# A change to a kernel

A Trainium2 kernel in raw Bass. Each change is traced through the code before it is run; then its result is given, and at the end why.

## The inputs

From the reference program:

~~~python
kernel_name = 'mk_hybrid_d2_jaxref_r8_120c12'
~~~

The reference program's inputs, by name, type and shape:

~~~text
L0_attn_a_x: float32 [16, 256, 128]
L0_attn_a_conv1_w: float32 [512, 1, 5]
L0_attn_a_conv1_b: float32 [512]
L0_attn_a_conv2_w: float32 [128, 4, 5]
L0_attn_a_conv2_b: float32 [128]
L0_attn_a_ln0_g: float32 [128]
L0_attn_a_ln0_b: float32 [128]
L0_attn_a_Wq: float32 [4, 128, 128]
L0_attn_a_bq: float32 [4, 128]
L0_attn_a_Wk: float32 [4, 128, 128]
L0_attn_a_bk: float32 [4, 128]
L0_attn_a_Wv: float32 [4, 128, 128]
L0_attn_a_bv: float32 [4, 128]
L0_attn_a_lnA_g: float32 [4, 128]
L0_attn_a_lnA_b: float32 [4, 128]
L0_attn_a_W1: float32 [128, 512]
L0_attn_a_b1: float32 [512]
L0_attn_a_W2: float32 [512, 128]
L0_attn_a_b2: float32 [128]
L0_attn_a_ln2_g: float32 [128]
L0_attn_a_ln2_b: float32 [128]
L0_attn_b_w_qkv: float32 [384, 128]
L0_attn_b_w_proj: float32 [128, 128]
L0_ffn_router_w: float32 [8, 128]
L0_ffn_router_b: float32 [8]
L0_ffn_expert_w: float32 [8, 128, 128]
L0_ffn_expert_b: float32 [8, 128]
L1_attn_a_Wqkv: float32 [128, 384]
L1_attn_a_bqkv: float32 [384]
L1_attn_a_Wo: float32 [128, 128]
L1_attn_a_bo: float32 [128]
L1_attn_b_Wqkv: float32 [384, 128]
L1_attn_b_bqkv: float32 [384]
L1_attn_b_Wo: float32 [128, 128]
L1_attn_b_bo: float32 [128]
L1_attn_b_wq: float32 [8]
L1_attn_b_wk: float32 [8]
L1_ffn_gamma: float32 [128]
L1_ffn_beta: float32 [128]
L1_ffn_Wr: float32 [128, 8]
L1_ffn_br: float32 [8]
L1_ffn_W1: float32 [8, 128, 512]
L1_ffn_b1: float32 [8, 512]
L1_ffn_W2: float32 [8, 512, 128]
L1_ffn_b2: float32 [8, 128]
~~~

## The kernel

This version passes the check below. Parts that the changes do not touch are left out, as marked.

~~~python
from collections import namedtuple
from contextlib import ExitStack
import numpy as np
import concourse.bass as bass
from concourse import mybir
F32 = mybir.dt.float32
BF16 = mybir.dt.bfloat16
U32 = mybir.dt.uint32
I32 = mybir.dt.int32
ALU = mybir.AluOpType
ACT = mybir.ActivationFunctionType
AX = mybir.AxisListType
P = 128
B = 16
N = 256
NT = N // P
C = 128
NH = 16
HD = C // NH
RW = 32
# ... lines 21 to 23 left out
MULT = 4
FF = 512
FJ = FF // P
E = 8
# ... lines 28 to 31 left out
PARTS = 2
HALF = B * NT // PARTS
SLOTS = 2 * P
MOST = HALF * P // SLOTS
TILES = 2 * MOST + E - 1
GY = 6
ROWS = TILES * SLOTS
GR = 4
GROUPS = HALF // GR
def semaphores(nc, ctx, prefix, names):
    sems = {n: nc.alloc_semaphore(f"{prefix}_{n}") for n in names.split()}
    def clear():
# ... lines 44 to 47 left out
def finished(eng, sem, n):
    if isinstance(n, int) and n < 0:
        return
    eng.wait_ge(sem, n + 1)
# ... lines 52 to 56 left out
def turn(nc, out, in_, ident):
    return nc.tensor.matmul(out, lhsT=in_, rhs=ident, start=True, stop=True, is_transpose=True)
def spread(ap, n):
    return ap.unsqueeze(len(ap.shape)).broadcast_to([*ap.shape, n])
def column(t, l):
    return t[:, :].rearrange("p (l o) -> p l o", o=1)[:, l, :]
def conv_phase(nc, g):
    U = 2
# ... lines 65 to 68 left out
    GC = 16
    NG = C // GC
    SH = TAPS + 1
    KR = SH * GC + 1
    QG = P // RW
    SETS = NG // QG
    RING = 3
    with ExitStack() as ctx:
        s = semaphores(nc, ctx, "cv", "x_first x_rest w later zero w1 w2 stats1 mv1 ve1 nm1 rstd1 shift1 out1 rt rT kept im0 im1 im2 "
                                      "c1 gl cy ys yt stats2 mv2 ve2 rstd2 out2 unt h")
        def sb(name, shape, dt=F32):
            return ctx.enter_context(nc.sbuf_tensor("cv_" + name, shape, dt))
# ... lines 81 to 87 left out
        wr = sb("wr", [P, NG, RW])
# ... lines 89 to 98 left out
        ys = sb("ys", [P, SETS, U, M2])
# ... lines 100 to 103 left out
        HT, ident, PS = g["HT"], g["ident"], g["PS"]
        shelf = [nc.dram_tensor(f"turned{k}", (C, NT * SPAN), F32, kind="Internal").ap() for k in range(2)]
        kept = [t.rearrange("(g c) (t x) -> c g t x", c=GC, t=NT) for t in shelf]
# ... lines 107 to 120 left out
        def _(sp):
# ... lines 122 to 129 left out
            for i in range(steps):
# ... lines 131 to 137 left out
                for k in range(SH):
                    at, par = divmod(k, NT)
# ... lines 140 to 185 left out
        def _(v):
# ... lines 187 to 218 left out
                v.tensor_copy(ys[:, :, :, :].rearrange("p s u m -> p (s u m)"), bank_y).then_inc(s["ys"], 1)
            def stats2(i):
                v.wait_ge(s["yt"], i + 1)
                finished(v, s["mv2"], i - 1)
                for u in range(U):
                    for t in range(NT):
                        at = (u * NT + t) * C
# ... lines 226 to 259 left out
        def _(pe):
            pe.wait_ge(s["w"], first)
            def turn_r(i):
                pe.wait_ge(s["out1"], i + 1)
                finished(pe, s["rT"], i - 1)
                for t in range(NT):
                    for u in range(U):
                        at = (t * U + u) * M2
# ... lines 268 to 301 left out
            def turn_back(i):
                pe.wait_ge(s["out2"], i + 1)
                finished(pe, s["h"], i - 1)
                for u in range(U):
                    for t in range(NT):
                        at = (u * NT + t) * M2
# ... lines 308 to 324 left out
        def _(act):
            act.preload_act_table_set("gelu_and_others")
            act.wait_ge(s["x_first"], 16)
            def normed1(i):
# ... lines 329 to 332 left out
                for u in range(U):
                    for t in range(NT):
                        k = u * NT + t
                        last = act.activation(r1[:, i % 2, u, t, :], xp[:, i * U + u, t, :], ACT.Identity,
                                              bias=shift[:, k:k + 1], scale=rstd[:, 0, k:k + 1])
                last.then_inc(s["out1"], 1)
            def hidden(i, k):
                act.wait_ge(s["zero"], 8)
                act.wait_ge(s["c1"], SETS * i + k + 1)
# ... lines 342 to 344 left out
            def save(i):
                act.wait_ge(s["unt"], i + 1)
                act.activation(hv[:, i], bank_b.rearrange("c (u p m) -> c u p m", u=U, p=NT), ACT.Identity,
                               bias=g["ln0_b"][:, 0:1], scale=g["ln0_g"][:, 0:1]).then_inc(s["h"], 1)
# ... lines 349 to 357 left out
def linear_phase(nc, g):
    U = 4
    K = B * L
    with ExitStack() as ctx:
        s = semaphores(nc, ctx, "la", "zero pkv pq kv q k qs ks kcs ksum kmean km kvm kvbd kv2 kv2s den dens z qc qsn out yz y "
                                      "stats mv ve nm rstd shift un unt h blank late rows")
        def sb(name, shape, dt=F32):
            return ctx.enter_context(nc.sbuf_tensor("la_" + name, shape, dt))
# ... lines 366 to 391 left out
        HT, ident, PS = g["HT"], g["ident"], g["PS"]
# ... lines 393 to 397 left out
        def rows(i, stored):
# ... lines 399 to 404 left out
        def _(sp):
            xd = g["x_dram"].rearrange("b (h p) c -> p b h c", p=P)
            sp.dma_start(g["X"][:, :, :, :], xd).then_inc(s["late"], 16)
            for dst, src in g["late_loads"]:
                sp.dma_start(dst, src).then_inc(s["late"], 16)
            sp.wait_ge(s["blank"], 1)
            for u in range(PARTS):
# ... lines 412 to 419 stand in the diff
            pool.memset(eps[:, :], LN_EPS_A).then_inc(s["zero"], 1)
            pool.memset(minus[:, :], -1.0).then_inc(s["zero"], 1)
            pool.memset(ones[:, :], 1.0).then_inc(s["zero"], 1)
            pool.wait_ge(s["zero"], 4)
            pool.memset(blank[:, :], 0.0).then_inc(s["blank"], 1)
            def root(i):
# ... lines 426 to 445 left out
        def _(v):
            def stats(i):
# ... lines 448 to 451 left out
                last.then_inc(s["stats"], 1)
            def aggr(i):
                u = i % U
                v.wait_ge(s["stats"], i + 1)
# ... lines 456 to 458 left out
            def take_kv(i):
                u = i % U
                bias = g["bkv"][:, layer(i), :].unsqueeze(1).broadcast_to([P, NT, 2 * C])
                v.wait_ge(s["pkv"], i + 1)
                v.tensor_tensor(kv[:, u], A[u].rearrange("p (h c) -> p h c", h=NT), bias, ALU.add).then_inc(s["kv"], 1)
# ... lines 464 to 484 left out
            def scaled(i):
# ... lines 486 to 488 left out
                v.tensor_tensor(y[:, u].rearrange("p h (n d) -> p (h n) d", d=HD),
                                A[u][:, 0:N].rearrange("p (n d) -> p n d", d=HD),
                                spread(z[:, u, :], HD), ALU.mult).then_inc(s["yz"], 1)
# ... lines 492 to 641 left out
def ffn_phase(nc, g):
    U = 2
    steps = B // U
    with ExitStack() as ctx:
        s = semaphores(nc, ctx, "ff", "zero fixed tick atick h0 up gl down y yt stats mv vareps rstd un ug ub x")
        def sb(name, shape, dt=F32):
            return ctx.enter_context(nc.sbuf_tensor("ff_" + name, shape, dt))
# ... lines 649 to 658 left out
        X, HT, ident, PS = g["X"], g["HT"], g["ident"], g["PS"]
        hv = HT[:, :, :].rearrange("p (i u) n -> p i u n", u=U)
        xv = X[:, :, :, :].rearrange("p (i u) h c -> p i u h c", u=U)
        up = [PS[:, 4 * u:4 * u + 2, :].rearrange("p b (j n) -> p (b j) n", n=N) for u in range(U)]
# ... lines 663 to 698 left out
                    v.scalar_tensor_tensor(out=y[:, u, :], in0=D[u][:, 0:N], scalar=g["b2"][:, 0:1],
                                           in1=h[:, par, u, :], op0=ALU.add, op1=ALU.add).then_inc(s["y"], 1)
# ... lines 701 to 775 left out
def moe0_phase(nc, g, name):
    U = 2
    steps = B // U
    EB = E // 2
# ... lines 780 to 782 left out
    with ExitStack() as ctx:
        s = semaphores(nc, ctx, name, "zero tick stats mv vareps rstd nm shift r rt rT lg lgb mx d eq rank best hot sum ex w ws wst "
                                      "wsT bias bx acc all side ptick part added")
        def sb(nm, shape, dt=F32):
            return ctx.enter_context(nc.sbuf_tensor(name + nm, shape, dt))
# ... lines 788 to 799 left out
        mx = sb("mx", [P, U, NT])
# ... lines 801 to 804 left out
        side = sb("side", [P, 2, EB, U, NT, C])
        X, ident, PS = g["X"], g["ident"], g["PS"]
        xv = X[:, :, :, :].rearrange("p (i u) h c -> p i u h c", u=U)
        T = [PS[:, 4 * u, :] for u in range(U)]
        R = [PS[:, 4 * u + 1, :] for u in range(U)]
# ... lines 810 to 854 left out
        def _(v):
# ... lines 856 to 865 left out
            def prepare(i, par, add_last_bias=lambda: None, beside=lambda k: None):
# ... lines 867 to 882 left out
                bias = g["rb0"][:, :].unsqueeze(1).broadcast_to([P, NT, E])
# ... lines 884 to 888 left out
                v.tensor_reduce(mt, lt, AX.X, ALU.max).then_inc(s["mx"], 1)
# ... lines 890 to 899 left out
                v.tensor_reduce(mt, ht, AX.X, ALU.max).then_inc(s["best"], 1)
# ... lines 901 to 950 left out
        def _(pe):
# ... lines 952 to 972 left out
            def prepare_bias(i):
# ... lines 974 to 978 left out
                last.then_inc(s["bias"], 1)
# ... lines 980 to 1007 left out
        def _(act):
# ... lines 1009 to 1036 left out
            def weigh(i, par, h):
                for u in range(U):
                    act.wait_ge(s["all"], ((i * NT + h) * 2 + 1) * U + u + 1)
                    for e in range(EB):
                        act.activation(side[:, par, e, u, h, :], Y[u][:, 1, e * C:(e + 1) * C], ACT.Copy,
                                       scale=hot[:, par, u, h, EB + e:EB + e + 1]).then_inc(s["side"], 1)
            def step(i, par, ahead):
# ... lines 1044 to 1049 left out
                weigh(i, par, 1)
                if ahead:
                    prepare_wsT(i + 1)
# ... lines 1053 to 1059 stand in the diff
    G = 4
    S = NH // G
    RING = 8
    KEYED = 3 * HD
    ROWS = KEYED + (2 if keep_max else 0)
    HN = NH // 2
    PAIRS = NH // 2
    normed = norm_eps is not None
# ... lines 1068 to 1096 left out
    SEG = 3 if causal else NT
    seg_len = P if causal else N
    with ExitStack() as ctx:
        s = semaphores(nc, ctx, name, "zero consts stats mv vareps rstd r rt rT qkv0 qkv1 raw0 raw sq ss sse ln root nwa "
# ... lines 1101 to 1104 left out
        def sb(nm, shape, dt=F32):
            return ctx.enter_context(nc.sbuf_tensor(name + nm, shape, dt))
# ... lines 1107 to 1124 left out
        mx = sb("mx", [P, NH, SEG])
# ... lines 1126 to 1134 left out
        X, ident, PS = g["X"], g["ident"], g["PS"]
# ... lines 1136 to 1138 left out
        if keep_max:
            MB = PS[:, 3:5, :]
# ... lines 1141 to 1159 left out
        if table:
            @block.sync
            def _(sp):
                sp.dma_start(g["wtab"][:, :, 0:FF + FJ], g["wtab_in"]).then_inc(s["vtab"], 16)
# ... lines 1164 to 1323 left out
        def _(v):
# ... lines 1325 to 1368 left out
            def prepare_hi(b):
# ... lines 1370 to 1372 left out
                for w in range(2):
                    rows = parts[:, b % 2, :, w, :, 0:KEYED].rearrange("p t n (k d) -> p t n k d", d=HD)
# ... lines 1375 to 1385 left out
            def prepare_max(b, j):
                v.wait_ge(s["top"], b * PAIRS + j + 1)
                bank = MB if b else MB0[j % 2]
# ... lines 1389 to 1477 left out
                v.scalar_tensor_tensor(out=x, in0=g["gy"][:, t % GY, 0, :], scalar=g["s1"][:, 1, t:t + 1], in1=x,
                                       op0=ALU.mult, op1=ALU.add).then_inc(s["tcm1"], 1)
                v.wait_ge(s["tcm1"], t + 1)
                v.scalar_tensor_tensor(out=x, in0=g["gy"][:, t % GY, 1, :], scalar=g["s2"][:, 1, t:t + 1], in1=x,
                                       op0=ALU.mult, op1=ALU.add).then_inc(s["tcm"], 1)
# ... lines 1483 to 1558 left out
        def _(pe):
# ... lines 1560 to 1583 left out
            def prepare_top(b, j):
# ... lines 1585 to 1588 left out
                bank = MB if b else MB0[j % 2]
                for t in range(NT):
                    keys = (t + 1) * P if causal else N
                    for i in range(2):
                        h = 2 * j + i
                        rows = slice(lane(h), lane(h) + KEYED)
# ... lines 1595 to 1604 left out
            def scores(b, j):
# ... lines 1606 to 1611 left out
                for t in range(NT):
                    lo = t * P if causal else 0
                    at = N if t else 0
                    for h in (2 * j, 2 * j + 1):
                        rows = slice(lane(h), lane(h) + ROWS)
# ... lines 1617 to 1621 left out
            def products(b, gg):
# ... lines 1623 to 1633 left out
                for t in range(NT):
                    lo = t * P if causal else 0
                    at = N if t else 0
# ... lines 1637 to 1828 left out
        def _(act):
            act.preload_act_table_set("natural_log_exp_and_others")
            def prepare_rT(b):
                act.wait_ge(s["rt"], b + 1)
                finished(act, s["qkv1"], b - 1)
                act.activation(rT[:, :], M0[:, 0:N], ACT.Copy).then_inc(s["rT"], 1)
            def prepare_root(b):
# ... lines 1836 to 1839 left out
                act.activation(rn[:, :, :], ln[:, :, :], ACT.Exp, scale=-0.5).then_inc(s["root"], 1)
# ... lines 1841 to 1844 left out
            def take_minus(b, half):
                act.wait_ge(s[("turn0", "turn1")[half]], b + 1)
                act.activation(qM[:, half * G // 2:(half + 1) * G // 2, :].rearrange("p g n -> p (g n)"),
                               M0.bitcast(BF16)[:, 0:G // 2 * N], ACT.Copy).then_inc(s[("qh0", "qh1")[half]], 1)
            def exps(b, h):
                act.wait_ge(s["sc"], b * NH + h + EXPS)
# ... lines 1851 to 1857 left out
            def complete_oT(b, half):
# ... lines 1859 to 1861 left out
                act.activation(oT[:, half * G // 2:(half + 1) * G // 2, :].rearrange("p g n -> p (g n)"), OB,
                               ACT.Copy).then_inc(s[("oT0", "oT1")[half]], 1)
            def complete_yT(b):
                act.wait_ge(s["yt"], b + 1)
                finished(act, s["proj"], b - 1)
                act.activation(yT[:, :], M0[:, 0:N], ACT.Copy).then_inc(s["yT"], 1)
# ... lines 1868 to 1914 left out
                prepare_root(0)
                take_k(0)
                prepare_rT(1)
# ... lines 1918 to 1927 stand in the diff
    half = sb("half", [P, GR])
    plus = sb("plus", [P, GR])
    minus = sb("minus", [P, GR])
    eps = sb("eps", [P, GR])
# ... lines 1932 to 1937 left out
    rstd2 = sb("rstd2", [P, U, HALF])
    nm = sb("nm", [P, U, HALF])
    scale1 = sb("scale1", [P, U, HALF])
# ... lines 1941 to 1947 stand in the diff
    h1 = sb("h1", [P, HALF, E])
    h2 = sb("h2", [P, HALF, E])
    ws = sb("ws", [P, HALF, E])
    mx = sb("mx", [P, HALF])
    s1, s2, pos = g["s1"], g["s2"], g["pos"]
# ... lines 1953 to 1955 left out
    gt = sb("gt", [P, E, MOST])
# ... lines 1957 to 1959 left out
    base = sb("base", [P, E])
    t1 = sb("t1", [P, HALF, E])
    t2 = sb("t2", [P, HALF, E])
    pf = sb("pf", [P, 2, HALF])
# ... lines 1964 to 1970 stand in the diff
    ZEROED = 11
    def part(i):
        u, gi = divmod(i, GROUPS)
        return u, slice(gi * GR, (gi + 1) * GR)
    def clear(pool):
# ... lines 1976 to 1980 left out
        for t in (ab, ca, cb):
            pool.memset(t[:, 0:8, :], 0.0).then_inc(s["zero"], 1)
# ... lines 1983 to 1989 stand in the diff
            last = v.bn_stats(st[:, t // HALF, t % HALF, :], xg[:, t, :])
        last.then_inc(s["stats"], 1)
    def aggr(v, i):
        v.wait_ge(s["stats"], i + 1)
        for t in range(i * GR, (i + 1) * GR):
            last = v.bn_aggr(mv[:, t // HALF, t % HALF, :], st[:, t // HALF, t % HALF, :])
        last.then_inc(s["mv"], 1)
    def root(pool, i, step):
# ... lines 1998 to 2010 left out
        if step == 2:
# ... lines 2012 to 2020 left out
            pool.tensor_tensor(shift2[:, u, ts], nm[:, u, ts], scale2[:, u, ts], ALU.mult).then_inc(s["cols"], 1)
    def scaled(act, i, side):
        u, _ = part(i)
        act.wait_ge(s["v6"], i + 1)
# ... lines 2025 to 2031 stand in the diff
        u, _ = part(i)
        v.wait_ge(s["v5"], i + 1)
        v.wait_ge(s["n"], 2 * i + 2)
        for t in range(i % GROUPS * GR, i % GROUPS * GR + GR):
            x = xg[:, u * HALF + t, :]
            last = v.tensor_scalar(x, x, scale1[:, u, t:t + 1], shift1[:, u, t:t + 1], ALU.mult, ALU.add)
        last.then_inc(s["xr"], 1)
    def turn_rows(pe, i, bank):
# ... lines 2040 to 2046 stand in the diff
        finished(act, s["lgm"], i - 2)
        act.activation(nT[:, i % 2, :], bank, ACT.Identity, bias=g["beta"][:, 0:1],
                       scale=g["gamma"][:, 0:1]).then_inc(s["nT"], 1)
    def logits(pe, i, bank):
        pe.wait_ge(s["nT"], i + 1)
        finished(pe, s["lgb"], i - 1)
        for t in range(GR):
# ... lines 2054 to 2062 left out
    def choose(v, u, part):
        if part == 0:
            v.wait_ge(s["lgb"], GROUPS * (u + 1))
            finished(v, s["best2"], u - 1)
            v.tensor_reduce(mx[:, :], lg[:, :, :], AX.X, ALU.max).then_inc(s["mx"], 1)
            v.wait_ge(s["mx"], u + 1)
            v.tensor_tensor(lg[:, :, :], lg[:, :, :], spread(mx[:, :], E), ALU.subtract).then_inc(s["d"], 1)
        if part == 1:
            v.wait_ge(s["ex"], u + 1)
            v.tensor_reduce(mx[:, :], pr[:, :, :], AX.X, ALU.add).then_inc(s["sum"], 1)
            v.wait_ge(s["sum"], u + 1)
            v.reciprocal(mx[:, :], mx[:, :]).then_inc(s["rsum"], 1)
            v.wait_ge(s["rsum"], u + 1)
            v.tensor_tensor(pr[:, :, :], pr[:, :, :], spread(mx[:, :], E), ALU.mult).then_inc(s["p"], 1)
            v.wait_ge(s["p"], u + 1)
            v.tensor_reduce(s1[:, u, :], pr[:, :, :], AX.X, ALU.max).then_inc(s["q2"], 1)
        if part == 2:
            v.wait_ge(s["q2"], u + 1)
            finished(v, s["p1"], u - 1)
            v.tensor_tensor(h1[:, :, :], pr[:, :, :], spread(s1[:, u, :], E), ALU.is_equal).then_inc(s["eq"], 1)
# ... lines 2083 to 2091 stand in the diff
                                   op0=ALU.mult, op1=ALU.add).then_inc(s["rest"], 1)
            v.wait_ge(s["rest"], u + 1)
            v.tensor_reduce(s2[:, u, :], ws[:, :, :], AX.X, ALU.max).then_inc(s["mx2"], 1)
            v.wait_ge(s["mx2"], u + 1)
            finished(v, s["f2"], u - 1)
            v.tensor_tensor(h2[:, :, :], ws[:, :, :], spread(s2[:, u, :], E), ALU.is_equal).then_inc(s["eq2"], 1)
# ... lines 2098 to 2100 left out
            v.tensor_reduce(mx[:, :], h2[:, :, :], AX.X, ALU.max).then_inc(s["best2"], 1)
            v.wait_ge(s["best2"], u + 1)
            v.tensor_tensor(h2[:, :, :], h2[:, :, :], spread(mx[:, :], E), ALU.is_equal).then_inc(s["hot2"], 1)
            v.wait_ge(s["hot2"], u + 1)
            finished(v, s["rank"], u - 1)
            v.tensor_tensor(ab[:, 8:, :], h1[:, :, :], h2[:, :, :], ALU.add).then_inc(s["both"], 1)
# ... lines 2107 to 2120 left out
    def ranks(pe, u, M):
        pe.wait_ge(s["zero"], ZEROED)
        pe.wait_ge(s["consts"], 1)
# ... lines 2124 to 2131 left out
    def place(v, u, part, M):
        rank = M[:, 0:HALF * E].rearrange("p (t e) -> p t e", e=E)
        total = M[:, HALF * E:HALF * E + E]
        many = g["many"][:, :].unsqueeze(1).broadcast_to([P, E, MOST])
        number = g["number"][:, :].unsqueeze(2).broadcast_to([P, TILES, E])
        if part == 0:
            v.wait_ge(s["rank"], u + 1)
            v.tensor_tensor(gt[:, :, :], spread(total, MOST), many, ALU.is_gt).then_inc(s["gt"], 1)
            v.wait_ge(s["gt"], u + 1)
            finished(v, s["base"], u - 1)
            v.tensor_reduce(na[:, 8:], gt[:, :, :], AX.X, ALU.add).then_inc(s["many"], 1)
            v.wait_ge(s["many"], u + 1)
            v.tensor_tensor(nb[:, 8:], na[:, 8:], na[:, 7:7 + E], ALU.add).then_inc(s["e1"], 1)
            v.wait_ge(s["e1"], u + 1)
            v.tensor_tensor(nd[:, 8:], nb[:, 8:], nb[:, 6:6 + E], ALU.add).then_inc(s["e2"], 1)
            v.wait_ge(s["e2"], u + 1)
            finished(v, s["ge"], u - 1)
            v.tensor_tensor(nb[:, 8:], nd[:, 8:], nd[:, 4:4 + E], ALU.add).then_inc(s["end"], 1)
            v.wait_ge(s["end"], u + 1)
            v.tensor_scalar(base[:, :], nb[:, 7:7 + E], float(SLOTS), None, ALU.mult).then_inc(s["base"], 1)
            v.tensor_tensor(ge[:, :, :], number, nb[:, 8:].unsqueeze(1).broadcast_to([P, TILES, E]),
                            ALU.is_ge).then_inc(s["ge"], 1)
            v.wait_ge(s["base"], u + 1)
            v.tensor_tensor(t1[:, :, :], rank, base[:, :].unsqueeze(1).broadcast_to([P, HALF, E]),
                            ALU.add).then_inc(s["rb"], 1)
        if part == 1:
            v.wait_ge(s["ge"], u + 1)
            v.tensor_reduce(tef[:, :], ge[:, :, :], AX.X, ALU.add).then_inc(s["tef"], 1)
            v.wait_ge(s["rb"], u + 1)
            v.tensor_tensor(t2[:, :, :], t1[:, :, :], h2[:, :, :], ALU.mult).then_inc(s["f2"], 1)
            v.tensor_tensor(h1[:, :, :], t1[:, :, :], h1[:, :, :], ALU.mult).then_inc(s["f1"], 1)
            v.wait_ge(s["tef"], u + 1)
            v.tensor_scalar(te[:, u, :], tef[:, :], float(E - 1), None, ALU.min).then_inc(s["te"], 1)
            v.wait_ge(s["f2"], u + 1)
            v.tensor_reduce(pf[:, 1, :], t2[:, :, :], AX.X, ALU.add).then_inc(s["p2"], 1)
            v.wait_ge(s["f1"], u + 1)
            v.tensor_reduce(pf[:, 0, :], h1[:, :, :], AX.X, ALU.add).then_inc(s["p1"], 1)
            v.wait_ge(s["p2"], u + 1)
            v.wait_ge(s["p1"], u + 1)
            v.tensor_copy(pos[:, u], pf[:, :, :]).then_inc(s["pos"], 1)
    def scatter(pool, u, t, k):
# ... lines 2173 to 2181 stand in the diff
def sparse_phase(nc, g, name, route, out=None):
    U = PARTS
    T2 = SLOTS // P
# ... lines 2185 to 2208 stand in the diff
        UP = [[PS[:, 1 + 2 * k + j, :] for j in range(2)] for k in range(2)]
        DN = PS[:, 5, :]
        M, M2 = PS[:, 6, :], PS[:, 7, :]
        block = ctx.enter_context(nc.Block())
        def tile_of(u, t):
            return xg[:, u * HALF + t, :]
        @block.sync
        def _(sp):
            def load_rows(q):
                u, i = divmod(q, TILES)
# ... lines 2219 to 2225 stand in the diff
                    sp.wait_ge(o["te"], u + 1)
                e = sp.value_load(te[0:1, u, i:i + 1], min_val=0, max_val=E - 1)
                finished(sp, s["y"], q - RING)
                sp.dma_start(wr[:, q % RING, :], g["wtab"][bass.ds(e, 1), :, :].rearrange("o p w -> p (o w)"))\
                  .then_inc(s[f"w{q % RING}"], 16)
# ... lines 2231 to 2236 stand in the diff
            load_rows(RING)
            load_rows(RING + 1)
# ... lines 2239 to 2276 stand in the diff
                v.wait_ge(s["up1"], q + 1)
                finished(v, s["down"], q - 2)
                for j in range(HJ, FJ):
                    last = v.tensor_scalar(hid[:, q % 2, j, :], UP[q % 2][1][:, (j - HJ) * SLOTS:(j - HJ + 1) * SLOTS],
                                           wr[:, q % RING, FF + j:FF + j + 1], 0.0, ALU.add, ALU.max)
                last.then_inc(s["rv"], 1)
# ... lines 2283 to 2300 stand in the diff
                if 12 <= q < 12 + GROUPS:
                    route.residual(v, GROUPS + q - 12)
                if 1 <= q <= GROUPS:
                    route.biased(v, GROUPS + q - 1, M2)
# ... lines 2305 to 2309 left out
                if q == 7:
                    route.choose(v, 1, 3)
                    route.count(v, 1)
# ... lines 2313 to 2320 stand in the diff
            relu(0)
# ... lines 2322 to 2341 stand in the diff
                u, i = divmod(q, TILES)
                if i == 0:
                    pe.wait_ge(o["te"], u + 1)
                expert[q] = pe.value_load(te[0:1, u, i:i + 1], min_val=0, max_val=E - 1)
                pe.wait_ge(s["xT"], q + 1)
                pe.wait_ge(s[f"w{q % RING}"], 16 * (q // RING + 1))
                for k in range(2):
                    finished(pe, s[("ra", "rv")[k]], q - 2)
                    for j in range(HJ):
                        at = (k * HJ + j) * P
# ... lines 2352 to 2354 left out
            def down(q):
# ... lines 2356 to 2364 left out
                last.then_inc(s["down"], 1)
# ... lines 2366 to 2383 left out
        def _(act):
# ... lines 2385 to 2390 left out
            def relu(q):
                act.wait_ge(s["up0"], q + 1)
                finished(act, s["down"], q - 2)
                for j in range(HJ):
                    last = act.activation(hid[:, q % 2, j, :], UP[q % 2][0][:, j * SLOTS:(j + 1) * SLOTS], ACT.Relu,
                                          bias=wr[:, q % RING, FF + j:FF + j + 1])
# ... lines 2397 to 2416 left out
def build(nc, d, out):
    with ExitStack() as ctx:
        def sb(name, shape, dt=F32):
            return ctx.enter_context(nc.sbuf_tensor(name, shape, dt))
        g = {"x_dram": d["x"]}
        g["X"] = sb("X", [P, B, NT, C])
        g["HT"] = sb("HT", [P, B, N])
        g["PS"] = ctx.enter_context(nc.psum_tensor("PS", [P, 8, 512], F32))
# ... lines 2425 to 2429 left out
        for n in CONV:
            g[n] = d[n]
# ... lines 2432 to 2437 stand in the diff
            full = g[name][tuple(slice(None) for _ in shape)]
            g[when].append((full, d[name]))
        const("ident", [P, P], "first_loads")
        for n in ("ln0_g", "ln0_b"):
            const(n, [P, 1], "first_loads")
        for n, shape in LATER.items():
            const(n, list(shape), "loads" if n in LINEAR else "late_loads")
# ... lines 2445 to 2450 left out
        g["s1"] = sb("s1", [P, PARTS, HALF])
        g["s2"] = sb("s2", [P, PARTS, HALF])
        g["pos"] = sb("pos", [P, PARTS, 2, HALF], U32)
        g["gy"] = sb("gy", [P, GY, 2, C])
        with ExitStack() as kept:
            route = routing(nc, kept, g, "m1a")
# ... lines 2457 to 2463 stand in the diff
LINEAR = ("Wq", "Wkv", "bq", "bkv", "lnA_g", "lnA_b", "head_mask", "pair_turn", "cosT", "sinT", "cosF", "sinF")
LATER = {
    "Wq": (P, L, C), "Wkv": (P, L, 2 * C), "bq": (P, L), "bkv": (P, L, 2 * C), "lnA_g": (P, L), "lnA_b": (P, L),
    "head_mask": (P, C), "pair_turn": (P, C), "cosT": (P, NT, C), "sinT": (P, NT, C), "cosF": (P, N), "sinF": (P, N),
    "W1": (P, FF), "b1": (P, FJ), "W2": (P, FJ, C), "b2": (P, 1), "ln2_g": (P, C), "ln2_b": (P, C),
    "rw0": (P, E), "rb0": (P, E), "ew0": (P, E, C), "eb0": (E, C), "first": (P, E),
    "a0_wqkv": (P, 3 * C), "a0_wo": (P, C),
    "a1_wqkv": (P, 3 * C), "a1_wo": (P, C), "a1_bqkv": (P, 3 * C), "a1_bo": (P, C), "tri": (P, NT, N),
# ... lines 2472 to 2478 stand in the diff
    t["ident"] = np.eye(P, dtype=np.float32)
    c = np.arange(C)
    t["head_mask"] = (c[:, None] // HD == c[None, :] // HD).astype(np.float32)
    m = np.zeros((C, C), np.float32)
    m[0::2, 1::2] = -np.eye(C // 2)
    m[1::2, 0::2] = np.eye(C // 2)
    t["pair_turn"] = m
    inv = np.float32(1.0) / np.float32(10000.0) ** (np.arange(0, C, 2, dtype=np.float32) / np.float32(C))
    freqs = np.repeat(np.arange(N, dtype=np.float32)[:, None] * inv[None, :].astype(np.float32), 2, axis=-1)
    cos, sin = np.cos(freqs).astype(np.float32), np.sin(freqs).astype(np.float32)
    t["cosF"], t["sinF"] = np.ascontiguousarray(cos.T), np.ascontiguousarray(sin.T)
    sign = np.where(c % 2 == 0, -1.0, 1.0).astype(np.float32)
    t["cosT"] = np.ascontiguousarray(cos.reshape(NT, P, C).transpose(1, 0, 2))
    t["sinT"] = np.ascontiguousarray((sin * sign).reshape(NT, P, C).transpose(1, 0, 2))
    t["first"] = np.tile(np.arange(E, 0, -1, dtype=np.float32), (P, 1))
# ... lines 2494 to 2499 stand in the diff
def conv_weights(w1, b1, w2, b2):
    gc, sh = 16, TAPS + 1
    ng = C // gc
    w1 = w1.reshape(ng, gc, MULT, TAPS)
    v1 = np.zeros((sh, gc, ng, NT, MULT), np.float32)
# ... lines 2505 to 2511 left out
        for at in range(3):
# ... lines 2513 to 2521 left out
    bias = np.repeat(b1.reshape(ng, 1, gc, MULT).transpose(0, 1, 3, 2), NT, axis=1)
    return {"c1_v": v1.reshape(sh * gc, -1), "c1_m": np.tile(eye, (sh, 1)), "c1_b": bias.reshape(1, -1),
            "c2_v": v2.reshape(P, -1), "c2_m": np.tile(eye, (NT * MULT, 1)), "c2_r": res.reshape(sh * gc + 1, -1)}
def laid_out(i):
    a = {}
    def every(v):
        return np.tile(np.asarray(v).reshape(1, -1), (P, 1))
# ... lines 2529 to 2574 left out
~~~

## The check

Each version is built for the chip and then run in the instruction-level simulator with its race detector on. The run must end, and the outputs must be finite and agree with the reference within bounds. A version can fail by a data race, a semaphore race, a deadlock, NaN or inf, wrong values, a read of memory that it has not written, or a refusal by the build. The simulator fills memory that was never written with NaN and refuses most reads of bytes that still belong to an earlier tile. The race detector takes semaphore waits and drains, with what follows from them, as order. Queue order serves between TensorE's matmuls and transposes, except in the row-tile case below; on another engine it does not order a compute instruction's write after an earlier compute instruction's read, whatever the distance. It also counts as data races, when nothing orders them, two engines on one PSUM bank and 32-partition quadrant, reads included; two matmuls from different row tiles of one tiling mode into one bank and quadrant; and two Pool instructions in which different Q7 cores both read or both write the same 16 partitions, the cores being counted from each operand's start partition. A wait on an engine's compute instruction covers its earlier compute instructions. Most reads of SBUF or PSUM bytes last written under another tensor's name are refused, padding included.

## Change 1, to the kernel above

~~~diff
--- before.py
+++ after.py
@@ -412,8 +412,11 @@
                 rows = g["xs"][u].rearrange("(k p f) c -> k p (f c)", p=P, f=SLOTS // P)
                 for k in range(TILES):
                     sp.dma_start(rows[k], blank[:, :]).then_inc(s["rows"], 16)
+            for k in range(TILES):
+                some = slice(k * SLOTS, (k + 1) * SLOTS)
+                sp.dma_start(g["xs_back"][some, :], g["blank_rows"][some, :]).then_inc(s["rows"], 16)
             sp.wait_ge(s["late"], 16 * (len(g["late_loads"]) + 1))
-            sp.wait_ge(s["rows"], 16 * PARTS * TILES)
+            sp.wait_ge(s["rows"], 16 * (PARTS + 1) * TILES)
         @block.gpsimd
         def _(pool):
             pool.memset(half[:, :], -0.5).then_inc(s["zero"], 1)
@@ -1053,7 +1056,7 @@
                 if i + 2 < steps:
                     prepare_r(i + 2)
             rounds(prepare, step)
-Routing = namedtuple("Routing", "s s1 s2 pos te clear consts stats aggr root residual scaled turn_rows take_rows "
+Routing = namedtuple("Routing", "s s1 s2 pos te tef clear consts stats aggr root residual scaled turn_rows take_rows "
                                 "logits biased choose exps count ranks place scatter")
 def attention_phase(nc, g, name, scale=1.0, norm_eps=None, weights=False, bias=False, causal=False, keep_max=False,
                     deflate=False, route=None, tail=False, table=False):
@@ -1918,10 +1921,10 @@
             steps(step)
             complete_oT(B - 1, 1)
             complete_yT(B - 1)
-def routing(nc, ctx, g, name):
+def routing(nc, ctx, g, name, back=False):
     s = semaphores(nc, ctx, name + "r", "zero stats mv vareps rstd v1 v2 v3 rstd2 v4 v5 v6 cols n xr nt nT lgm lgb mx d ex sum rsum p q2 eq "
                                         "rank1 best hot1 rest mx2 eq2 rank2 best2 hot2 both c1 c2 c4 c8 rank gt many e1 "
-                                        "e2 end base rb f1 p1 f2 p2 pos ge tef te sc0 sc1 consts")
+                                        "e2 end base rb f1 p1 f2 p2 pos ge tef te sc0 sc1 consts ids")
     U = PARTS
     def sb(nm, shape, dt=F32):
         return ctx.enter_context(nc.sbuf_tensor(name + nm, shape, dt))
@@ -1941,7 +1944,7 @@
     shift1 = sb("shift1", [P, U, HALF])
     scale2 = sb("scale2", [P, U, HALF])
     shift2 = sb("shift2", [P, U, HALF])
-    n = sb("n", [P, U, HALF, C])
+    n = sb("n", [P, U, HALF, C + 2 * back])
     nT = sb("nT", [P, 2, GR * P])
     lg = sb("lg", [P, HALF, E])
     pr = sb("pr", [P, HALF, E])
@@ -1964,7 +1967,7 @@
     ge = sb("ge", [P, TILES, E])
     tef = sb("tef", [P, TILES])
     te = sb("te", [P, U, TILES], I32)
-    X, ident, xs = g["X"], g["ident"], g["xs"]
+    X, ident, xs = g["X"], g["ident"], [g["xs"][0], g["xs_back"] if back else g["xs"][1]]
     xg = X[:, :, :, :].rearrange("p b h c -> p (b h) c")
     first = g["first"][:, :].unsqueeze(1).broadcast_to([P, HALF, E])
     bias = g["rb1"][:, :].unsqueeze(1).broadcast_to([P, GR, E])
@@ -1983,7 +1986,11 @@
         for t in (na, nb, nd):
             pool.memset(t[:, 0:8], 0.0).then_inc(s["zero"], 1)
         pool.wait_ge(s["zero"], ZEROED)
+    def best1(u):
+        return n[:, u, :, C + 1] if back and u == 1 else mx[:, :]
     def consts(act):
+        if back:
+            act.activation(n[:, 1, :, C], g["ids"][:, :], ACT.Copy).then_inc(s["ids"], 1)
         act.activation(trinb[:, :], g["trin"][:, :], ACT.Copy).then_inc(s["consts"], 1)
     def stats(v, i):
         for t in range(i * GR, (i + 1) * GR):
@@ -2025,7 +2032,7 @@
         act.wait_ge(s["cols"], 2 * i + 2)
         for t in range(2 * side, 2 * side + 2):
             t += i % GROUPS * GR
-            last = act.activation(n[:, u, t, :], xg[:, u * HALF + t, :], ACT.Identity, bias=shift2[:, u, t:t + 1],
+            last = act.activation(n[:, u, t, 0:C], xg[:, u * HALF + t, :], ACT.Identity, bias=shift2[:, u, t:t + 1],
                                   scale=scale2[:, u, t:t + 1])
         last.then_inc(s["n"], 1)
     def residual(v, i):
@@ -2040,7 +2047,7 @@
         pe.wait_ge(s["n"], 2 * i + 2)
         finished(pe, s["nT"], i - 1)
         for t in range(GR):
-            last = turn(nc, bank[:, t * P:(t + 1) * P], n[:, i // GROUPS, i % GROUPS * GR + t, :], ident[:, :])
+            last = turn(nc, bank[:, t * P:(t + 1) * P], n[:, i // GROUPS, i % GROUPS * GR + t, 0:C], ident[:, :])
         last.then_inc(s["nt"], 1)
     def take_rows(act, i, bank):
         act.wait_ge(s["nt"], i + 1)
@@ -2083,9 +2090,9 @@
             v.wait_ge(s["eq"], u + 1)
             v.tensor_tensor(h1[:, :, :], h1[:, :, :], first, ALU.mult).then_inc(s["rank1"], 1)
             v.wait_ge(s["rank1"], u + 1)
-            v.tensor_reduce(mx[:, :], h1[:, :, :], AX.X, ALU.max).then_inc(s["best"], 1)
+            v.tensor_reduce(best1(u), h1[:, :, :], AX.X, ALU.max).then_inc(s["best"], 1)
             v.wait_ge(s["best"], u + 1)
-            v.tensor_tensor(h1[:, :, :], h1[:, :, :], spread(mx[:, :], E), ALU.is_equal).then_inc(s["hot1"], 1)
+            v.tensor_tensor(h1[:, :, :], h1[:, :, :], spread(best1(u), E), ALU.is_equal).then_inc(s["hot1"], 1)
         if part == 3:
             v.wait_ge(s["hot1"], u + 1)
             v.scalar_tensor_tensor(out=ws[:, :, :], in0=h1[:, :, :], scalar=-2.0, in1=pr[:, :, :],
@@ -2173,9 +2180,11 @@
         if t == 0 and k == 0:
             pool.wait_ge(s["pos"], u + 1)
             pool.wait_ge(s["n"], 2 * GROUPS * (u + 1))
+            if back and u == 1:
+                pool.wait_ge(s["ids"], 1)
         pool.indirect_dma_start(xs[u], bass.IndirectOffsetOnAxis(ap=pos[:, u, k, t:t + 1], axis=0),
-                                n[:, u, t, :], None).then_inc(s[f"sc{u}"], 16)
-    return Routing(s=s, s1=s1, s2=s2, pos=pos, te=te, clear=clear, consts=consts,
+                                n[:, u, t, 0:C + 2 * (back and u == 1)], None).then_inc(s[f"sc{u}"], 16)
+    return Routing(s=s, s1=s1, s2=s2, pos=pos, te=te, tef=tef, clear=clear, consts=consts,
                    stats=stats, aggr=aggr, root=root, residual=residual, scaled=scaled, turn_rows=turn_rows,
                    take_rows=take_rows, logits=logits, biased=biased, choose=choose, exps=exps, count=count, ranks=ranks,
                    place=place, scatter=scatter)
@@ -2185,24 +2194,43 @@
     Q = U * TILES
     RING = 4
     HJ = FJ // 2
+    back = out is not None
     COMBINE = TILES + 4
+    COLLECT = TILES + 2
+    SETS = HALF // GR
+    def returned(q):
+        return back and q >= TILES
+    def landed(eng, q):
+        if returned(q):
+            eng.wait_ge(s[f"b{(q - TILES) % RING}"], 32 * ((q - TILES) // RING + 1))
+        else:
+            eng.wait_ge(s[f"y{q % RING}"], 16 * (q // RING + 1))
     with ExitStack() as ctx:
         s = semaphores(nc, ctx, name, "w0 w1 w2 w3 x0 x1 x2 x3 xt xT up0 up1 ra rv "
-                                      "down y y0 y1 y2 y3 g0 g1 g2 g3 g4 g5 cm1 cm stored")
+                                      "down y y0 y1 y2 y3 g0 g1 g2 g3 g4 g5 cm1 cm stored"
+                                      + " b0 b1 b2 b3 side dst z0 z1 z2 z3 zm1 zm" * back)
         o = route.s
         def sb(nm, shape, dt=F32):
             return ctx.enter_context(nc.sbuf_tensor(name + nm, shape, dt))
         wr = sb("wr", [P, RING, WROW])
-        xin = sb("xin", [P, RING, T2, C])
+        xin = sb("xin", [P, RING, T2, C + 2 * back])
         xT = sb("xT", [P, 2, SLOTS])
         hid = sb("hid", [P, 2, FJ, SLOTS])
         yo = sb("yo", [P, RING, T2, C])
+        if back:
+            side = sb("side", [P, T2])
+            dst = sb("dst", [P, RING, T2], U32)
+            whole = wr[:, :, :].rearrange("p r w -> p (r w)")
+            held_rows = [hid[:, k].rearrange("p j n -> p (j n)") for k in range(2)] + [whole[:, k * GR * T2 * C:(k + 1) * GR * T2 * C]
+                                                                                  for k in range(2)]
+            zy = [t.rearrange("p (k t c) -> p k t c", k=2, t=GR) for t in held_rows]
+            zrows = g["z"][0:2 * HALF * P, :].rearrange("(k i t p) c -> k i p t c", k=2, t=GR, p=P)
         gy = g["gy"]
         X, ident, PS = g["X"], g["ident"], g["PS"]
         W2e = g["W2e"]
         s1, s2, pos, te = route.s1, route.s2, route.pos, route.te
         xg = X[:, :, :, :].rearrange("p b h c -> p (b h) c")
-        xs, ys = g["xs"], g["ys"]
+        xs, ys = [g["xs"][0], g["xs_back"] if back else g["xs"][1]], g["ys"]
         xt_rows = [rows.rearrange("(i h p) c -> p i h c", h=T2, p=P) for rows in xs]
         yt_rows = [rows.rearrange("(i h p) c -> p i h c", h=T2, p=P) for rows in ys]
         XT = PS[:, 0, :]
@@ -2219,7 +2247,9 @@
                 if i == 0:
                     sp.wait_ge(o[f"sc{u}"], 16 * 2 * HALF)
                 finished(sp, s["xt"], q - RING)
-                sp.dma_start(xin[:, q % RING], xt_rows[u][:, i]).then_inc(s[f"x{q % RING}"], 16)
+                if returned(q - RING):
+                    sp.wait_ge(s["dst"], q - RING - TILES + 1)
+                sp.dma_start(xin[:, q % RING, :, 0:xs[u].shape[1]], xt_rows[u][:, i]).then_inc(s[f"x{q % RING}"], 16)
             def load(q):
                 u, i = divmod(q, TILES)
                 if i == 0:
@@ -2231,6 +2261,14 @@
             def store(q):
                 sp.wait_ge(s["y"], q + 1)
                 sp.dma_start(yt_rows[q // TILES][:, q % TILES], yo[:, q % RING]).then_inc(s[f"y{q % RING}"], 16)
+            def load_back(i):
+                for k in range(2):
+                    sp.dma_start(zy[i][:, k], zrows[k, i]).then_inc(s[f"z{i}"], 16)
+            def store_out(u, i):
+                og = out.rearrange("(i s) (h p) c -> i p s h c", s=2, p=P)
+                sp.wait_ge(s[("cm", "zm")[u]], GR * (i + 1))
+                at = u * SETS + i
+                sp.dma_start(og[at], X[:, 2 * at:2 * at + 2]).then_inc(s["stored"], 16)
             for q in range(RING):
                 load(q)
                 load_rows(q)
@@ -2239,38 +2277,62 @@
             for q in range(RING, Q):
                 if q + 2 < Q:
                     load_rows(q + 2)
-                store(q - RING)
+                if not returned(q - RING):
+                    store(q - RING)
                 load(q)
-            for q in range(Q - RING, Q):
-                store(q)
-            if out is not None:
-                og = out.rearrange("(i s) (h p) c -> i p s h c", s=2, p=P)
-                for i in range(B // 2):
-                    sp.wait_ge(s["cm"], 4 * i + 4)
-                    sp.dma_start(og[i], X[:, 2 * i:2 * i + 2]).then_inc(s["stored"], 16)
+            if back:
+                sp.wait_ge(s["down"], Q)
+                sp.wait_ge(s["y"], Q)
+                for k in range(RING):
+                    landed(sp, Q - 1 - k)
+                for i in range(SETS):
+                    load_back(i)
+                store_out(0, 0)
+                store_out(0, 1)
+                for i in range(SETS):
+                    if i >= 2:
+                        store_out(0, i)
+                    store_out(1, i)
                 sp.wait_ge(s["stored"], B // 2 * 16)
-            for k in range(RING):
-                sp.wait_ge(s[f"y{k}"], 16 * ((Q - 1 - k) // RING + 1))
+            else:
+                for q in range(Q - RING, Q):
+                    store(q)
+                for k in range(RING):
+                    landed(sp, Q - 1 - k)
         @block.gpsimd
         def _(pool):
-            def gather(u):
-                for k in range(RING):
-                    pool.wait_ge(s[f"y{k}"], 16 * (((u + 1) * TILES - 1 - k) // RING + 1))
-                for t in range(HALF):
-                    finished(pool, s["cm"], u * HALF + t - GY)
-                    for k in range(2):
-                        pool.indirect_dma_start(gy[:, (u * HALF + t) % GY, k, :], None, ys[u],
-                                                bass.IndirectOffsetOnAxis(ap=pos[:, u, k, t:t + 1], axis=0))\
-                            .then_inc(s[f"g{(u * HALF + t) % GY}"], 16)
+            def gather(at):
+                t, k = divmod(at, 2)
+                if at == 0:
+                    for j in range(RING):
+                        landed(pool, TILES - 1 - j)
+                if k == 0:
+                    finished(pool, s["cm"], t - GY)
+                pool.indirect_dma_start(gy[:, t % GY, k, :], None, ys[0],
+                                        bass.IndirectOffsetOnAxis(ap=pos[:, 0, k, t:t + 1], axis=0))\
+                    .then_inc(s[f"g{t % GY}"], 16)
+            def send_back(q):
+                pool.wait_ge(s["y"], q + 1)
+                pool.wait_ge(s["dst"], q - TILES + 1)
+                for h in range(T2):
+                    pool.indirect_dma_start(g["z"], bass.IndirectOffsetOnAxis(ap=dst[:, q % RING, h:h + 1], axis=0),
+                                            yo[:, q % RING, h, :], None).then_inc(s[f"b{(q - TILES) % RING}"], 16)
             for i in range(GROUPS, 2 * GROUPS):
                 for step in range(3):
                     route.root(pool, i, step)
             for at in range(2 * HALF):
                 pool.wait_ge(s["down"], 8 + at // 3)
                 route.scatter(pool, 1, at // 2, at % 2)
-            gather(0)
-            if out is not None:
-                gather(1)
+            if back:
+                for q in range(TILES, Q):
+                    send_back(q)
+                    if q >= COLLECT:
+                        gather(q - COLLECT)
+                for at in range(Q - COLLECT, 2 * HALF):
+                    gather(at)
+            else:
+                for at in range(2 * HALF):
+                    gather(at)
         @block.vector
         def _(v):
             def relu(q):
@@ -2283,18 +2345,40 @@
             def take_out(q):
                 v.wait_ge(s["down"], q + 1)
                 if q >= RING:
-                    v.wait_ge(s[f"y{q % RING}"], 16 * (q // RING))
+                    landed(v, q - RING)
                 v.tensor_tensor(yo[:, q % RING], DN[:, 0:T2 * C].rearrange("p (h c) -> p h c", h=T2),
                                 wr[:, q % RING, FF + FJ:WROW].unsqueeze(1).broadcast_to([P, T2, C]), ALU.add).then_inc(s["y"], 1)
-            def combine(u, t):
-                x = tile_of(u, t)
-                v.wait_ge(o["xr"], GROUPS * (u + 1))
-                v.wait_ge(s[f"g{(u * HALF + t) % GY}"], 32 * ((u * HALF + t) // GY + 1))
-                v.scalar_tensor_tensor(out=x, in0=gy[:, (u * HALF + t) % GY, 0, :], scalar=s1[:, u, t:t + 1], in1=x,
+            def address(q):
+                at = q - TILES
+                v.wait_ge(s[f"x{q % RING}"], 16 * (q // RING + 1))
+                if returned(q - RING):
+                    landed(v, q - RING)
+                finished(v, s["dst"], at - 1)
+                v.tensor_scalar(side[:, :], xin[:, q % RING, :, C + 1], route.tef[:, at:at + 1], float(E),
+                                ALU.add, ALU.not_equal).then_inc(s["side"], 1)
+                v.wait_ge(s["side"], at + 1)
+                v.scalar_tensor_tensor(out=dst[:, q % RING, :], in0=side[:, :], scalar=float(HALF * P),
+                                       in1=xin[:, q % RING, :, C], op0=ALU.mult, op1=ALU.add).then_inc(s["dst"], 1)
+            def combine(t):
+                x = tile_of(0, t)
+                v.wait_ge(o["xr"], GROUPS)
+                v.wait_ge(s[f"g{t % GY}"], 32 * (t // GY + 1))
+                v.scalar_tensor_tensor(out=x, in0=gy[:, t % GY, 0, :], scalar=s1[:, 0, t:t + 1], in1=x,
                                        op0=ALU.mult, op1=ALU.add).then_inc(s["cm1"], 1)
-                v.wait_ge(s["cm1"], u * HALF + t + 1)
-                v.scalar_tensor_tensor(out=x, in0=gy[:, (u * HALF + t) % GY, 1, :], scalar=s2[:, u, t:t + 1], in1=x,
+                v.wait_ge(s["cm1"], t + 1)
+                v.scalar_tensor_tensor(out=x, in0=gy[:, t % GY, 1, :], scalar=s2[:, 0, t:t + 1], in1=x,
                                        op0=ALU.mult, op1=ALU.add).then_inc(s["cm"], 1)
+            def combine_back(i):
+                v.wait_ge(o["xr"], 2 * GROUPS)
+                v.wait_ge(s[f"z{i}"], 32)
+                for k, weight in enumerate((s1, s2)):
+                    if k:
+                        v.wait_ge(s["zm1"], GR * (i + 1))
+                    for j in range(GR):
+                        t = i * GR + j
+                        x = tile_of(1, t)
+                        v.scalar_tensor_tensor(out=x, in0=zy[i][:, k, j, :], scalar=weight[:, 1, t:t + 1], in1=x,
+                                               op0=ALU.mult, op1=ALU.add).then_inc(s[("zm1", "zm")[k]], 1)
             def aside(q):
                 if 1 <= q <= GROUPS:
                     route.residual(v, q - 1)
@@ -2313,8 +2397,10 @@
                 if q == 9:
                     route.place(v, 1, 0, M)
                     route.place(v, 1, 1, M)
-                if COMBINE <= q < COMBINE + HALF:
-                    combine(0, q - COMBINE)
+                if back and q >= COLLECT + 3 and (q - COLLECT - 3) % 2 == 0:
+                    combine((q - COLLECT - 3) // 2)
+                if not back and COMBINE <= q < COMBINE + HALF:
+                    combine(q - COMBINE)
             for i in range(GROUPS, 2 * GROUPS):
                 route.stats(v, i)
                 route.aggr(v, i)
@@ -2322,20 +2408,27 @@
             for q in range(Q):
                 if q + 1 < Q:
                     relu(q + 1)
+                if returned(q + 1) and q + 1 < Q:
+                    address(q + 1)
                 take_out(q)
                 aside(q)
-            for t in range(Q - COMBINE, HALF):
-                combine(0, t)
-            if out is not None:
-                for t in range(HALF):
-                    combine(1, t)
+            if back:
+                done = (Q - COLLECT - 2) // 2
+                for t in range(done, HALF - SETS):
+                    combine(t)
+                for i in range(SETS):
+                    combine_back(i)
+                    combine(HALF - SETS + i)
+            else:
+                for t in range(Q - COMBINE, HALF):
+                    combine(t)
         @block.tensor
         def _(pe):
             def turn_in(q):
                 pe.wait_ge(s[f"x{q % RING}"], 16 * (q // RING + 1))
                 finished(pe, s["xT"], q - 1)
                 for h in range(T2):
-                    last = turn(nc, XT[:, h * P:(h + 1) * P], xin[:, q % RING, h, :], ident[:, :])
+                    last = turn(nc, XT[:, h * P:(h + 1) * P], xin[:, q % RING, h, 0:C], ident[:, :])
                 last.then_inc(s["xt"], 1)
             expert = {}
             def up(q):
@@ -2432,6 +2525,9 @@
         g["wtab"] = nc.dram_tensor("expert_rows", (E, P, WROW), F32, kind="Internal").ap()
         g["wtab_in"] = d["wtab"]
         g["xs"] = [nc.dram_tensor(f"rows_in{u}", (ROWS, C), F32, kind="Internal").ap() for u in range(PARTS)]
+        g["xs_back"] = nc.dram_tensor("rows_marked", (ROWS, C + 2), F32, kind="Internal").ap()
+        g["blank_rows"] = d["blank_rows"]
+        g["z"] = nc.dram_tensor("rows_back", (2 * HALF * P + ROWS, C), F32, kind="Internal").ap()
         g["ys"] = [nc.dram_tensor(f"rows_out{u}", (ROWS, C), F32, kind="Internal").ap() for u in range(PARTS)]
         def const(name, shape, when="loads"):
             g[name] = sb("k_" + name, shape)
@@ -2457,7 +2553,7 @@
             attention_phase(nc, g, "a1", scale=HD ** -0.5, bias=True, causal=True, keep_max=True, route=route)
             sparse_phase(nc, g, "m1a", route)
         with ExitStack() as kept:
-            route = routing(nc, kept, g, "m1b")
+            route = routing(nc, kept, g, "m1b", back=True)
             attention_phase(nc, g, "a2", norm_eps=1e-6, weights=True, bias=True, keep_max=True, route=route, tail=True)
             sparse_phase(nc, g, "m1b", route, out)
 CONV = ("c1_v", "c1_m", "c1_b", "c2_v", "c2_m", "c2_r")
@@ -2472,7 +2568,7 @@
     "a2_wqkv": (P, 3 * C), "a2_wo": (P, C), "a2_bqkv": (P, 3 * C), "a2_bo": (P, C), "a2_wn": (P, 2 * C),
     "gamma": (P, 1), "beta": (P, 1), "rw1": (P, E), "rb1": (P, E), "b1e": (P, E, FJ),
     "W2e": (P, E, FJ, C), "b2e": (E, C),
-    "trin": (P, P), "many": (P, MOST), "number": (P, TILES),
+    "ids": (P, HALF), "trin": (P, P), "many": (P, MOST), "number": (P, TILES),
 }
 def tables():
     t = {}
@@ -2494,6 +2590,10 @@
     q = np.arange(N).reshape(NT, P).transpose(1, 0)
     t["tri"] = np.where(np.arange(N)[None, None, :] <= q[:, :, None], 0.0, -3e38).astype(np.float32)
     t["trin"] = -(np.arange(P)[:, None] >= np.arange(P)[None, :]).astype(np.float32)
+    t["ids"] = (np.arange(HALF)[None, :] * P + np.arange(P)[:, None]).astype(np.float32)
+    t["blank_rows"] = np.zeros((ROWS, C + 2), np.float32)
+    t["blank_rows"][:, C] = HALF * P + np.arange(ROWS)
+    t["blank_rows"][:, C + 1] = -100.0
     t["many"] = np.tile(np.arange(MOST, dtype=np.float32) * SLOTS, (P, 1))
     t["number"] = np.tile(np.arange(TILES, dtype=np.float32), (P, 1))
     return t
~~~

### Trace

1. Hunks in order.
- linear_phase: 23 DMAs `blank_rows` → `xs_back`, on `rows`; wait raised to `16 * (PARTS + 1) * TILES`.
- Routing: `tef` exported, new `ids` semaphore, `n` widened to C+2 when `back`; `xs[1]` becomes `xs_back`; `best1` puts the u=1 rank into column C+1; `consts` writes column C; `scaled` and `turn_rows` use 0:C; `scatter` sends 130 columns for u=1.
- sparse_phase: `landed`, semaphores b0-b3, side, dst, z0-z3, zm1, zm; `xin` widened; `side`, `dst`, views `zy` over `hid` and `wr`, `zrows` over `z`.
- SP: `load_back`, `store_out`. Pool: `send_back`, `gather` per index. Vector: `address`, `combine`, `combine_back`.
- build and tables: `xs_back`, `z`, `ids`, `blank_rows`.

2. Constants: HALF=16, SLOTS=256, MOST=8, TILES=23, ROWS=5888, Q=46, COLLECT=25, SETS=4. `rows` receives 2·23+23=69 DMAs, and the wait is 16·69. That matches, and it precedes every later scatter into `xs_back`. `ids` is in LATER and not in LINEAR, so it joins `late_loads`, whose wait counts `len(g["late_loads"]) + 1`. How `d` gets `blank_rows` is in left-out lines.

3. Does the marker identify the side? `first` is 8-e, so `best1` holds 8-e1 exactly. `tef` counts the ends not above the tile number, which is the tile's expert. `ALU.add` then `ALU.not_equal` with 8.0 gives 0 for the first choice and 1 for the second. `dst` is 2048·side + t·128+p. Blank rows have -100, so side is 1 even when `tef` is 8, and dst is 2048+2048+row. The maximum is 4096+5887=9983, and `z` has 9984 rows. Each destination is unique, since a token appears once per expert. All 4096 read rows are written, because each token has two different experts.

4. Can stale rows spoil this? `xs_back` is used only when `back`, hence only by m1b; the m1a scatter goes to `rows_in1`. Every unscattered row keeps its blank marker.

5. `best1(1)` replaces `mx` for `best` and `hot1`. Column C+1 is written by Vector and `hot1` waits `best`. Later `best2` writes `mx`, whose last reader was `p`, already waited. The scatter waits `pos >= 2`, which follows on Vector, `n >= 32`, and `ids >= 1` for column C. `C + 2 * (back and u == 1)` is 128 for u=0, equal to the width of `rows_in0`. All 130 columns therefore have a writer under the name `n`.

6. xin: `load_rows(27)` is the first with `returned(23)`; it waits `xt >= 24` and `dst >= 1`, so both readers of slot 3 are done. The two added columns are filled by each u=1 load and read only by `address`, after `x{q % RING}`. The next increment of that semaphore comes behind `dst`, so no other increment can meet the wait.

7. `address(q)` at q=23, 27, 45: at=0 skips `finished`; at=4 waits `dst >= 4` and `landed(23)`, i.e. b0 ≥ 32; at=22 waits `landed(41)`, b2 ≥ 160. This covers the DMA reading `dst` from slot q%4, and `side` is free once the previous `dst` is done. `tef` was finished at q==9, inside `place(v, 1, 1, M)`. Operands are fp32 SBUF from partition 0, with a [P,1] pointer scalar; the output is U32 holding exact integers.

8. b counts: each `send_back` gives two increments of 16. The same semaphore is reused four steps later, after `take_out` has waited `landed(v, q - RING)`. So 32 per turn means both landed; the Trainium skill's DMA page says only the full increment marks the data landed, and no two turns overlap. That wait also protects `yo`. For q=23..26 it falls on y of 19..22, stored by SP at iterations 23..26.

9. Deadlock? Pool runs send_back(23), (24), (25), then gather(0), which waits y for 19..22. SP reaches store(22) at iteration 26, after load_rows(27) and load_rows(28), needing dst 1 and 2. Vector produces dst 1 at iteration 22 and dst 2 at 23, needing no b. address(27) and (28) need sends 23 and 24, both before the gather. address(30) needs send 26, after gather(0), which depends only on those stores. The chain advances.

10. Does `combine` stall? combine(t) at q=28+2t needs gather(2t+1), issued by Pool at q=26+2t, whose send needs take_out(26+2t), already done. gather(12) at q=37 needs cm ≥ 1, from q=28. The last in-loop trip is q=44, t=8; `done` = 19//2 = 9. The tail covers 9, 10, 11, then `combine(12+i)` after each `combine_back(i)`, so all 16. Pool's tail is 21..31, with the in-loop maximum 45-25=20. gather(30) needs cm ≥ 10, met before any wait on combine_back's later sets.

11. `load_back` overwrites `hid` and `wr`. SP first waits `down >= 46` and `y >= 46`. Down completes after PE's earlier `up` reads of `wr` and after both relu engines; y covers `take_out`'s bias read. `landed` for 45..42 means b2, b1, b0 at 192 and b3 at 160; totals for 23 sends are 6, 6, 6, 5 turns, so all of `z` has landed. Sizes: each zy is 2·4·128=1024 floats; `hid[:, k]` is 4·256=1024, and the `wr` slices end at 2048, below 4·644 as the printed columns imply. zrows maps (k,i,t,p) to 2048k+(4i+t)128+p, agreeing with dst. z{i} ≥ 32 covers both halves before they are read.

12. Stores: `store_out(0,i)` needs cm ≥ 4(i+1), tiles 4i..4i+3; `store_out(1,i)` needs zm ≥ 4(i+1), X batches 8+2i. That makes eight stores, waited as 128. SP waits nothing that Vector needs later: load_back of all sets is issued before the first store. `combine_back` waits `xr` at 8 and `zm1` between its two passes.

13. m1a (`back` False): stores 0..41 in the loop, then 42..45; `landed` reduces to y; u=0 combines as before. The old u=1 branch was taken only with `out`, and its waits are replaced in steps 8 to 12. Added space is a few hundred bytes per partition (`n` 256, `xin` 64, `ids` 64, `dst` 32, `side` 8); no total can be formed from the printed lines.

14. Weighing: no fault met. The riskiest new access is the reload of `z` into `wr` and `hid`, closed by `sp.wait_ge(s["down"], Q)`, `sp.wait_ge(s["y"], Q)` and `landed(sp, Q - 1 - k)`. What remains open is the unseen handling of inputs, and space. The forecast is a pass.

Verdict before the run: it passes the check (chance of passing: 84 in 100).

### Result

The version passed the check. It also gave the right result on a Trainium2 chip.

## Why change 1 passed

A near version failed with a data race:

~~~text
RaceCondition: Single-core race (core 0)
WRITE(rows_back) without proper synchronization with prior op WRITE(rows_back) that updates m1b_b0 to 32, but this WRITE only waited on m1b_b0 >= 0 since its last clear or decrement (32 increments before that are not counted). Both are SDMA packets (numbered per (queue, engine) ring, over the whole run, in the order their producers registered them): prior is packet #193 on SWDGE queue 0 (qPoolDynamic) engine 8; current is packet #195 on SWDGE queue 0 (qPoolDynamic) engine 8: same ring (engine 8), but no packet from #193 up to (not including) #195 carries DMB or WB, and a bit on the later packe [cut]
[cut]
~~~

From that version to this one:

~~~diff
--- before.py
+++ after.py
@@ -413,7 +413,7 @@
                 for k in range(TILES):
                     sp.dma_start(rows[k], blank[:, :]).then_inc(s["rows"], 16)
-            marked = g["xs_back"].rearrange("(k r) c -> k r c", r=SLOTS)
             for k in range(TILES):
-                sp.dma_start(marked[k], g["blank_rows"]).then_inc(s["rows"], 16)
+                some = slice(k * SLOTS, (k + 1) * SLOTS)
+                sp.dma_start(g["xs_back"][some, :], g["blank_rows"][some, :]).then_inc(s["rows"], 16)
             sp.wait_ge(s["late"], 16 * (len(g["late_loads"]) + 1))
             sp.wait_ge(s["rows"], 16 * (PARTS + 1) * TILES)
@@ -2528,5 +2528,5 @@
         g["xs_back"] = nc.dram_tensor("rows_marked", (ROWS, C + 2), F32, kind="Internal").ap()
         g["blank_rows"] = d["blank_rows"]
-        g["z"] = nc.dram_tensor("rows_back", (2 * HALF * P + SLOTS, C), F32, kind="Internal").ap()
+        g["z"] = nc.dram_tensor("rows_back", (2 * HALF * P + ROWS, C), F32, kind="Internal").ap()
         g["ys"] = [nc.dram_tensor(f"rows_out{u}", (ROWS, C), F32, kind="Internal").ap() for u in range(PARTS)]
         def const(name, shape, when="loads"):
@@ -2592,6 +2592,6 @@
     t["trin"] = -(np.arange(P)[:, None] >= np.arange(P)[None, :]).astype(np.float32)
     t["ids"] = (np.arange(HALF)[None, :] * P + np.arange(P)[:, None]).astype(np.float32)
-    t["blank_rows"] = np.zeros((SLOTS, C + 2), np.float32)
-    t["blank_rows"][:, C] = HALF * P + np.arange(SLOTS)
+    t["blank_rows"] = np.zeros((ROWS, C + 2), np.float32)
+    t["blank_rows"][:, C] = HALF * P + np.arange(ROWS)
     t["blank_rows"][:, C + 1] = -100.0
     t["many"] = np.tile(np.arange(MOST, dtype=np.float32) * SLOTS, (P, 1))
~~~

The easiest place to break is the scatter into `rows_back`. `send_back` issues indirect DMAs, two per tile, and those of different tiles are in flight together: nothing makes the Pool wait for one send before the next. Sends that overlap are safe only if no destination row is named twice among them.

Real rows get 2048·side + token, each once. Unscattered rows keep their marker, and `t["blank_rows"][:, C] = HALF * P + np.arange(ROWS)` with `"blank_rows"][:, C + 1] = -100.0` (side 1) sends them to 4096 + row, a separate row for each of 5888. `z` has `2 * HALF * P + ROWS` = 9984 rows, so the largest index, 9983, fits.

The near version had only `SLOTS` = 256 dump rows, the same markers loaded into every 256-row block. Blank rows at one offset in two tiles then shared a destination. Its message reports just that: two writes of `rows_back`, the prior one updating `m1b_b0` to 32, the later having waited only for `m1b_b0 >= 0`, on one ring with no barrier between. Real rows are named once each in both versions, so only blank rows can collide, and the lines that differ give each of them its own row.

The rule, from the message and the DMA page: writes on one queue are not ordered by it. On the chip the collision would touch only dump rows, which `zrows` never reads; that version's chip run is not shown.

The trace in hindsight. Step 3 decided it: "Each destination is unique", with the maximum 9983 against 9984 rows. It did not say outright that sends of different tiles overlap unordered, which is why uniqueness matters. Step 5 misstates a wait: `2 * GROUPS * (u + 1)` is 16 for u=1, not 32, and 16 is all that `n` ever receives. Step 8's "no two turns overlap" is about the turns of one semaphore, where it holds, since `take_out` waits `landed(v, q - RING)`; sends on different semaphores do overlap. Step 14 named the reload of `z` as the riskiest access; the near run shows it was the unordered scatter. Step 11 took the `wr` row as 644 "as the printed columns imply", though WROW's definition is left out: FF + FJ + C = 512 + 4 + 128. Step 2 left the `d` entry for `blank_rows`, and step 13 left space; the run settles both.

To carry over. When several indirect DMAs scatter into one DRAM tensor without waits between them, check that padding rows, as well as real rows, get distinct destinations across all of them and that the tensor holds the largest index.
